# A change to a kernel

A Trainium2 kernel in raw Bass. Each change is traced through the code before it is run; then its result is given, and at the end why.

## The inputs

The reference program's inputs, by name, type and shape:

~~~text
L0_attn_x: float32 [2, 4096, 256]
L0_attn_Wq: float32 [256, 256]
L0_attn_Wk: float32 [256, 256]
L0_attn_Wv: float32 [256, 256]
L0_attn_Walpha: float32 [256, 16]
L0_attn_Wbeta: float32 [256, 16]
L0_attn_A_log: float32 [16]
L0_attn_dt_bias: float32 [16]
L0_attn_Wgate: float32 [256, 256]
L0_attn_Wout: float32 [256, 256]
L0_attn_rms_w: float32 [16]
L0_ffn_gate_w: float32 [32, 256]
L0_ffn_gate_b: float32 [32]
L0_ffn_w1: float32 [32, 257, 1024]
L0_ffn_w2: float32 [32, 1025, 256]
L0_c: float32 [2, 256]
L0_wmod: float32 [256, 1536]
L1_attn_q_w: float32 [256, 256]
L1_attn_q_b: float32 [256]
L1_attn_k_w: float32 [256, 256]
L1_attn_k_b: float32 [256]
L1_attn_v_w: float32 [256, 256]
L1_attn_v_b: float32 [256]
L1_attn_pk_w: float32 [256, 256]
L1_attn_pk_b: float32 [256]
L1_attn_pv_w: float32 [256, 256]
L1_attn_pv_b: float32 [256]
L1_ffn_gate_w: float32 [12, 256]
L1_ffn_expert_bias: float32 [12]
L1_ffn_w1: float32 [8, 512, 256]
L1_ffn_w2: float32 [8, 256, 512]
L1_c: float32 [2, 256]
L1_wmod: float32 [256, 1536]
~~~

## The kernel

This version passes the check below. Parts that the changes do not touch are left out, as marked.

~~~python
import concourse.bass as bass
from concourse import mybir
from concourse.alu_op_type import AluOpType as ALU
from contextlib import ExitStack
F32 = mybir.dt.float32
ACT = mybir.ActivationFunctionType
AX = mybir.AxisListType
AP = bass.AP
BATCH, SEQ, DIM = 2, 4096, 256
TOKENS = BATCH * SEQ
P = 128
HALVES = DIM // P
HEADS, HEAD = 16, 16
CHUNK = 16
GROUPS = TOKENS // (P * CHUNK)
GROUPS_PER_BATCH = GROUPS // BATCH
CHUNKS = TOKENS // CHUNK
MODS = 6 * DIM
MOD_SA, MOD_CA, MOD_GA, MOD_SB, MOD_CB, MOD_GB = range(6)
START = 1
def at(signals):
    return signals + START
class Semaphores:
# ... lines 24 to 29 left out
    def from_zero(self, name):
        self.unstarted.append(self.nc.alloc_semaphore(self.prefix + name))
        return self.unstarted[-1]
# ... lines 33 to 38 left out
            def _(sync):
                for s in self.all:
                    sync.sem_inc(s, START)
class Chain:
    def __init__(self, engine, sem, start=0):
        self.engine, self.sem, self.start, self.steps = engine, sem, start, 0
        self.last = (sem, start)
# ... lines 46 to 49 left out
        self.last = (self.sem, self.start + self.steps)
        return instruction.then_inc(self.sem, 1)
    def tell(self, instruction, sem, value):
        self.last = (sem, value)
# ... lines 54 to 62 left out
def build_modulation(nc, d):
    with ExitStack() as ctx:
        sb = lambda name, shape: ctx.enter_context(nc.sbuf_tensor(name, shape, F32))
        sem = Semaphores(nc, ctx, "")
        c_raw = sb("mod_c", [P, 2, HALVES * BATCH])
        c_silu = sb("mod_c_silu", [P, 2, HALVES * BATCH])
        weights = sb("mod_weights", [P, 2, HALVES, MODS])
# ... lines 70 to 93 left out
            def _(act):
                act.wait_ge(loaded, at(64))
                act.activation(c_silu[:, :, :], c_raw[:, :, :], ACT.Silu).then_inc(silued, 1)
                act.wait_ge(multiplied, at(1))
                for l in range(2):
                    ins = act.copy(rows[:, l, :], out_ps[:, l, 0:MODS])
                    ins.then_inc(copied, 1)
            @block.tensor
            def _(pe):
                pe.wait_ge(silued, at(1))
                for l in range(2):
                    for n in range(MODS // 512):
                        for k in range(HALVES):
                            mm = pe.matmul(out_ps[:, l, n * 512:(n + 1) * 512], c_silu[:, l, k * BATCH:(k + 1) * BATCH],
                                           weights[:, l, k, n * 512:(n + 1) * 512], start=(k == 0), stop=(k == HALVES - 1))
                mm.then_inc(multiplied, 1)
# ... lines 110 to 146 left out
def layernorm_scale(vec, seq, x, moments, scale_shift, tiles, rooted, rooted_value, out=None):
# ... lines 148 to 154 left out
def layernorm_steps(vec, seq, x, stats, moments, scale_shift, tiles, rooted, rooted_value, variances_ready, variances_value, out=None):
    layernorm_moments(vec, seq, x, stats, moments, scale_shift, tiles, variances_ready, variances_value)
    layernorm_scale(vec, seq, x, moments, scale_shift, tiles, rooted, rooted_value, out)
PROJ = 4 * DIM + 2 * HEADS
# ... lines 159 to 168 left out
def build_delta_chunks(nc, d, gamma_last):
# ... lines 170 to 172 left out
    with ExitStack() as ctx:
        sb = lambda name, shape: ctx.enter_context(nc.sbuf_tensor(name, shape, F32))
        ps = lambda name, shape: ctx.enter_context(nc.psum_tensor(name, shape, F32))
        sem = Semaphores(nc, ctx, "dc_")
        weights = sb("dc_weights", [P, HALVES, PROJ])
        ident = sb("dc_ident", [P, P])
# ... lines 179 to 197 left out
        last = sb("dc_last", [P, HEADS, HEAD])
# ... lines 199 to 226 left out
        with nc.Block() as block:
# ... lines 228 to 275 left out
            def _(pe):
                pe.wait_ge(consts, at(80))
                def turn(g, n):
# ... lines 279 to 542 left out
def build_state_scan(nc, d, gamma_last):
    N = TILE_CHUNKS
    with ExitStack() as ctx:
        sb = lambda name, shape: ctx.enter_context(nc.sbuf_tensor("ss_" + name, shape, F32))
        ps = lambda name, shape: ctx.enter_context(nc.psum_tensor("ss_" + name, shape, F32))
        sem = Semaphores(nc, ctx, "ss_")
        both = range(2)
        ident = sb("ident", [P, P])
# ... lines 551 to 587 left out
        with nc.Block() as block:
# ... lines 589 to 622 left out
            def _(pe):
                pe.wait_ge(consts, at(32))
                def turn(tile, i, pair):
# ... lines 626 to 718 left out
def build_delta_outputs(nc, d):
# ... lines 720 to 723 left out
    with ExitStack() as ctx:
        sb = lambda name, shape: ctx.enter_context(nc.sbuf_tensor("do_" + name, shape, F32))
        ps = lambda name, shape: ctx.enter_context(nc.psum_tensor("do_" + name, shape, F32))
        sem = Semaphores(nc, ctx, "do_")
        ident = sb("ident", [P, P])
        w_out = sb("w_out", [P, HALVES, DIM])
        rms_w = sb("rms_w", [P, HEAD])
        both = range(2)
# ... lines 732 to 743 left out
        y_ps = [ps(f"y_ps{i}", [P, 512]) for i in range(2)]
# ... lines 745 to 750 left out
        with nc.Block() as block:
# ... lines 752 to 777 left out
            def _(act):
                with act.Fori(0, GROUPS // 2) as r:
                    for parity in both:
                        g = r * 2 + parity
                        act.wait_ge(rows_in[parity], at((r + 1) * 48))
                        act.activation(gate[parity][:, :, :], gate[parity][:, :, :], ACT.Silu).then_inc(gate_silu, 1)
                        act.wait_ge(rms_ready, at(g + 1))
                        act.activation(rms[:, 1, :], rms[:, 0, :], ACT.Sqrt).then_inc(rms_rooted, 1)
                        for j in range(T):
                            act.wait_ge(turned, at(g * T + j + 1))
                            act.wait_ge(projected, at(g * T + j - 1 if j >= 2 else g * T))
                            act.copy(flat(oT[j % 2][:, :, :]), tr_ps[j % 2][:, 0:2 * P]).then_inc(oT_ready, 1)
            @block.gpsimd
            def _(pool):
                pool.wait_ge(consts, at(48))
                with pool.Fori(0, GROUPS // 2) as r:
                    for parity in both:
                        g = r * 2 + parity
                        pool.wait_ge(gate_silu, at(g + 1))
                        rows = gate[parity][:, :, :].rearrange("p t (h e) -> p (t h) e", e=HEAD)
                        pool.tensor_tensor(rows, rows, rms_w[:, :].unsqueeze(1).broadcast_to([P, T * HEADS, HEAD]), ALU.mult).then_inc(gate_scaled, 1)
# ... lines 799 to 872 left out
EXPERTS, TOP, HIDDEN = 32, 8, 1024
HC = HIDDEN // P
def build_token_choice(nc, d, merged, chosen):
    T = CHUNK
    VEC_STEPS = 41
    with ExitStack() as ctx:
        sb = lambda name, shape: ctx.enter_context(nc.sbuf_tensor("tc_" + name, shape, F32))
        ps = lambda name, shape: ctx.enter_context(nc.psum_tensor("tc_" + name, shape, F32))
        sem = Semaphores(nc, ctx, "tc_")
        ident = sb("ident", [P, P])
# ... lines 883 to 885 left out
        both = range(2)
# ... lines 887 to 900 left out
        consts, order, var_ready, rooted, h_ready, turned, hT_ready = map(sem, (
            "consts", "order", "var_ready", "rooted", "h_ready", "turned", "hT_ready"))
        routed, logits_out, peak_ready, exp_done, chosen_ready, chosen_turned, chosen_copied, summed, merged_out = map(sem, (
# ... lines 904 to 907 left out
        with nc.Block() as block:
            @block.sync
            def _(sync):
                sync.dma_start(ident[:, :], d["ident"]).then_inc(consts, 16)
                sync.dma_start(gate_w[:, :, :], d["gate0_wT"].rearrange("(k p) n -> p k n", p=P)).then_inc(consts, 16)
                sync.dma_start(gate_b[:, :], d["gate0_b"]).then_inc(consts, 16)
                for g in range(GROUPS):
                    i = g % 2
                    if g >= 2:
                        sync.wait_ge(turned, at((g - 1) * T))
                    sync.dma_start(flat(hm[i][:, :, :]), chunk_rows(d["x1"], g)).then_inc(rows_in[i], 16)
                    for n, m in enumerate((MOD_SB, MOD_CB)):
                        sync.dma_start(mod[i][:, n, :], mod_row(d, 0, g, m)).then_inc(rows_in[i], 16)
# ... lines 921 to 963 left out
            def _(act):
                act.wait_ge(consts, at(48))
                with act.Fori(0, GROUPS // 2) as r:
                    for parity in both:
# ... lines 968 to 970 left out
                        for j in range(T):
                            act.wait_ge(turned, at(g * T + j + 1))
                            act.wait_ge(routed, at(g * T + j - 1 if j >= 2 else g * T))
                            act.copy(flat(hT[j % 2][:, :, :]), tr_ps[j % 2][:, 0:2 * P]).then_inc(hT_ready, 1)
# ... lines 975 to 983 left out
                for n in range(GROUPS):
                    act.wait_ge(chosen_turned, at(n + 1))
                    act.copy(chosen_T[:, n * T:(n + 1) * T, :].rearrange("p t e -> p (t e)"), ch_ps[n % 2][:, :]).then_inc(chosen_copied, 1)
                act.wait_ge(summed, at(1))
                for b in range(BATCH):
                    for k in range(HALVES):
                        act.copy(merged[:, k, :, b], mg_ps[:, b, k, :]).then_inc(merged_out, 1)
# ... lines 991 to 1022 left out
def build_experts(nc, d, merged, expert_out):
    DEPTH = 4
    with ExitStack() as ctx:
        sb = lambda name, shape: ctx.enter_context(nc.sbuf_tensor("ex_" + name, shape, F32))
        ps = lambda name, shape: ctx.enter_context(nc.psum_tensor("ex_" + name, shape, F32))
        sem = Semaphores(nc, ctx, "ex_")
        ident = sb("ident", [P, P])
        w1 = [sb(f"w1_{i}", [P, HALVES, HIDDEN]) for i in range(DEPTH)]
        w2 = [sb(f"w2_{i}", [P, HC, DIM]) for i in range(DEPTH)]
# ... lines 1032 to 1036 left out
        rows_ready, rows_turned, picked_ready = map(sem, ("rows_ready", "rows_turned", "picked_ready"))
        passed = sem("passed")
# ... lines 1039 to 1043 left out
        consts, w1_done, h_ready, gelu_ready, w2_done, outs_ready, outs_turned, finished = map(sem, (
# ... lines 1045 to 1047 left out
        ROUNDS = EXPERTS // DEPTH
        sem.start()
        with nc.Block() as block:
            @block.sync
            def _(sync):
                sync.dma_start(ident[:, :], d["ident"]).then_inc(consts, 16)
                sync.dma_start(w1_bias[:, :, :], d["w1_bias"]).then_inc(consts, 16)
                sync.dma_start(w2_bias[:, :], d["w2_all"][:, HIDDEN, :]).then_inc(consts, 16)
                def load_w1(e, i):
                    sync.dma_start(w1[i][:, :, :], d["w1_all"][bass.ds(e, 1), 0:DIM, :].rearrange("a (k p) n -> (a p) k n", p=P)).then_inc(w1_in[i], 16)
                def load_w2(e, i):
                    sync.dma_start(w2[i][:, :, :], d["w2_all"][bass.ds(e, 1), 0:HIDDEN, :].rearrange("a (p c) n -> (a p) c n", p=P)).then_inc(w2_in[i], 16)
# ... lines 1060 to 1072 left out
            def _(pe):
                pe.wait_ge(consts, at(48))
                with pe.Fori(0, ROUNDS) as r:
                    for i in range(DEPTH + 2):
# ... lines 1077 to 1086 left out
                        if 0 < i <= DEPTH:
# ... lines 1088 to 1090 left out
                            pe.sem_inc(passed, 1)
# ... lines 1092 to 1103 left out
            def _(act):
                with act.Fori(0, ROUNDS) as r:
                    for i in range(DEPTH):
                        act.wait_ge(w1_done, at(r * DEPTH + i - 1 if i >= 2 else r * DEPTH))
                        act.copy(picked[:, i % 2, :, :], merged[:, :, bass.ds(r * DEPTH + i, 1), :].rearrange("p k a b -> p k (a b)")).then_inc(picked_ready, 1)
                    for i in range(DEPTH):
                        act.wait_ge(h_ready, at(r * DEPTH + i + 1))
                        act.wait_ge(w2_done, at(r * DEPTH + i - 1 if i >= 2 else r * DEPTH))
                        act.activation(gelu[i % 2][:, :, :], hidden[i % 2][:, :, :], ACT.Gelu).then_inc(gelu_ready, 1)
            @block.vector
            def _(vec):
                vec.wait_ge(consts, at(48))
                with vec.Fori(0, ROUNDS) as r:
                    for i in range(DEPTH + 2):
# ... lines 1118 to 1121 left out
                        if 0 < i <= DEPTH:
# ... lines 1123 to 1125 left out
                            vec.tensor_tensor(hidden[n % 2][:, :, :], h_ps[n % 2][:, :, :],
                                              spread(w1_bias[:, bass.ds(r * DEPTH + n, 1), :].rearrange("p a c -> p (a c)"), BATCH), ALU.add).then_inc(h_ready, 1)
                        if i > 1:
                            n = i - 2
                            vec.wait_ge(w2_done, at(r * DEPTH + n + 1))
                            vec.tensor_copy(outs[:, bass.ds(r * DEPTH + n, 1), :].rearrange("b a f -> b (a f)"), o_ps[n % 2][:, :]).then_inc(outs_ready, 1)
# ... lines 1132 to 1135 left out
def build_scatter(nc, d, chosen, expert_out):
    T = CHUNK
    with ExitStack() as ctx:
        sb = lambda name, shape: ctx.enter_context(nc.sbuf_tensor("sc_" + name, shape, F32))
        ps = lambda name, shape: ctx.enter_context(nc.psum_tensor("sc_" + name, shape, F32))
        sem = Semaphores(nc, ctx, "sc_")
        x = [sb(f"x{i}", [P, T, DIM]) for i in range(2)]
        gb = [sb(f"gb{i}", [P, DIM]) for i in range(2)]
        weights = [sb(f"weights{i}", [EXPERTS, P * T]) for i in range(2)]
        outs = [sb(f"outs{i}", [EXPERTS, DIM]) for i in range(2)]
        gated = [sb(f"gated{i}", [P, 2, DIM]) for i in range(2)]
        y_ps = [ps(f"y_ps{i}", [P, 2, DIM]) for i in range(2)]
        copied, summed, y_used, x_ready = map(sem, ("copied", "summed", "y_used", "x_ready"))
# ... lines 1149 to 1151 left out
        ROUNDS = GROUPS // 2
        sem.start()
        with nc.Block() as block:
            @block.sync
            def _(sync):
                with sync.Fori(0, ROUNDS) as r:
                    for i in range(2):
                        g = r * 2 + i
                        sync.wait_ge(x_out[i], at(r * 16))
                        sync.dma_start(flat(x[i][:, :, :]), chunk_rows(d["x1"], g)).then_inc(rows_in[i], 16)
                        sync.dma_start(gb[i][:, :], mod_row(d, 0, g, MOD_GB)).then_inc(rows_in[i], 16)
                    for i in range(2):
                        g = r * 2 + i
                        sync.wait_ge(x_ready, at((g + 1) * PAIRS_OF_TILES))
                        sync.dma_start(chunk_rows(d["x2"], g), flat(x[i][:, :, :])).then_inc(x_out[i], 16)
                for i in range(2):
                    sync.wait_ge(x_out[i], at(ROUNDS * 16))
            @block.scalar
            def _(act):
                with act.Fori(0, ROUNDS) as r:
                    for i in range(2):
                        g = r * 2 + i
                        act.wait_ge(summed, at(r * 2 * PAIRS_OF_TILES))
                        act.copy(weights[i][:, :], chosen[:, :, :].rearrange("e b s -> e (b s)")[:, bass.ds(g * (P * T), P * T)]).then_inc(copied, 1)
                        act.copy(outs[i][:, :], expert_out[:, bass.ds(r, 1), :].rearrange("e b f -> e (b f)")).then_inc(copied, 1)
            @block.tensor
            def _(pe):
                with pe.Fori(0, ROUNDS) as r:
                    for i in range(2):
                        g = r * 2 + i
                        pe.wait_ge(copied, at((g + 1) * 2))
                        for jj in range(PAIRS_OF_TILES):
                            n = g * PAIRS_OF_TILES + jj
                            pe.wait_ge(y_used, at(n - 1 if jj >= 2 else g * PAIRS_OF_TILES))
                            for s in range(2):
                                j = jj * 2 + s
                                mm = pe.matmul(y_ps[jj % 2][:, s, :], weights[i][:, j:P * T:T], outs[i][:, :], start=True, stop=True)
                            mm.then_inc(summed, 1)
            @block.vector
            def _(vec):
                with vec.Fori(0, ROUNDS) as r:
                    for i in range(2):
                        g = r * 2 + i
                        vec.wait_ge(rows_in[i], at((r + 1) * 32))
                        for jj in range(PAIRS_OF_TILES):
                            n = g * PAIRS_OF_TILES + jj
                            vec.wait_ge(summed, at(n + 1))
                            vec.tensor_tensor(gated[jj % 2][:, :, :], y_ps[jj % 2][:, :, :], gb[i][:, :].unsqueeze(1).broadcast_to([P, 2, DIM]), ALU.mult).then_inc(y_used, 1)
                            vec.wait_ge(y_used, at(n + 1))
                            vec.tensor_tensor(x[i][:, jj * 2:jj * 2 + 2, :], x[i][:, jj * 2:jj * 2 + 2, :], gated[jj % 2][:, :, :], ALU.add).then_inc(x_ready, 1)
# ... lines 1202 to 1206 left out
ALL_STEPS = BATCH * STEPS
NEG = -1e30
TAKEN = -3e38
FFN_EXPERTS, ALL_EXPERTS, DFF = 8, 12, 512
FC = DFF // P
TILES = TOKENS // P
PICKS = 2
SLOT_TILES = PICKS * TILES + FFN_EXPERTS
# ... lines 1215 to 1232 left out
def build_window_attention(nc, d, logits):
# ... lines 1234 to 1237 left out
    with ExitStack() as ctx:
        sb = lambda name, shape, dt=F32: ctx.enter_context(nc.sbuf_tensor("wa_" + name, shape, dt))
        ps = lambda name, shape: ctx.enter_context(nc.psum_tensor("wa_" + name, shape, F32))
        sem = Semaphores(nc, ctx, "wa_")
        ident = sb("ident", [P, P])
# ... lines 1243 to 1251 left out
        both = range(2)
# ... lines 1253 to 1288 left out
        consts, cleared, order, var_ready, rooted, h_ready = map(sem, ("consts", "cleared", "order", "var_ready", "rooted", "h_ready"))
        h_in, x_in, x_out = ([sem(f"{n}{i}") for i in both] for n in ("h_in", "x_in", "x_out"))
        turned, hT_ready, wide_done, wide_out, carried, v_done, v_used, o_done, o_used = map(sem, (
            "turned", "hT_ready", "wide_done", "wide_out", "carried", "v_done", "v_used", "o_done", "o_used"))
        products_ready, scored, sc_used, rest_ready, exp_done, near_done, probs_ready, probs_turned, probs_T_ready, x_ready = map(sem, (
            "products_ready", "scored", "sc_used", "rest_ready", "exp_done", "near_done", "probs_ready", "probs_turned", "probs_T_ready", "x_ready"))
        passed = sem("passed")
        CONSTS = 16 * 15
        CLEARED = 8
        var3_ready, rooted3, h3_ready, h3_out, h3_turned, h3T_ready, routed, logits_used, zeros_ready, zeroed = map(sem, (
            "var3_ready", "rooted3", "h3_ready", "h3_out", "h3_turned", "h3T_ready", "routed", "logits_used", "zeros_ready", "zeroed"))
        sem.start()
        with nc.Block() as block:
            @block.sync
            def _(sync):
                for tile, name in ((ident, "ident"), (ones, "ones"), (means, "means"), (nears, "nears"), (col_bias, "col_bias"),
                                   (band, "band"), (keep, "keep")):
# ... lines 1306 to 1344 left out
            def _(pe):
                pe.wait_ge(consts, at(CONSTS))
                pe.wait_ge(cleared, at(CLEARED))
                def turn(it, i):
# ... lines 1349 to 1446 left out
            def _(act):
# ... lines 1448 to 1455 left out
                def copy_h3(it):
                    for n in range(NT // 2):
                        act.wait_ge(h3_turned, at(it * (NT // 2) + n + 1))
                        act.copy(h3T[:, :, n * 2 * P:(n + 1) * 2 * P], tr_ps[:, :].rearrange("p (k t) -> p k t", k=HALVES)).then_inc(h3T_ready, 1)
                def copy_turned(it):
                    for n in range(NT // 2):
                        act.wait_ge(turned, at(it * (NT // 2) + n + 1))
                        act.copy(hT[:, :, n * 2 * P:(n + 1) * 2 * P], tr_ps[:, :].rearrange("p (k t) -> p k t", k=HALVES)).then_inc(hT_ready, 1)
                def carry(it, i):
                    act.copy(phT[:, :, 0:1], phT[:, :, STEP:STEP + 1]).then_inc(carried, 1)
                    act.copy(kT[i][:, :, 0:WINDOW], kT[1 - i][:, :, STEP:STEP + WINDOW]).then_inc(carried, 1)
# ... lines 1467 to 1482 left out
                def step(it, i, r, front, norm):
# ... lines 1484 to 1490 left out
                    for j in range(NT):
                        act.wait_ge(probs_turned, at(it * NT + j + 1))
                        act.copy(probs_T[j % 2][:, :, :].rearrange("p c q -> p (c q)"), pt_ps[:, 0:2 * P]).then_inc(probs_T_ready, 1)
# ... lines 1494 to 1505 left out
                for n in range(SLOT_TILES // ZERO_TILES):
                    rows = d["xs"][n * ZERO_TILES * P:(n + 1) * ZERO_TILES * P, :]
# ... lines 1508 to 1517 left out
                act.wait_ge(zeroed, at(SLOT_TILES // ZERO_TILES * 16))
# ... lines 1519 to 1534 left out
            def _(vec):
# ... lines 1536 to 1539 left out
                vec.sem_inc(cleared, 1)
# ... lines 1541 to 1566 left out
                def take_logits(seq, it):
                    vec.wait_ge(routed, at(it + 1))
                    seq.tell(vec.tensor_tensor(logits[:, bass.ds(it * NT, NT), :], v_ps[1][:, 0:NT * ALL_EXPERTS].rearrange("p (n e) -> p n e", n=NT),
                                               gate_b[:, :].unsqueeze(1).broadcast_to([P, NT, ALL_EXPERTS]), ALU.add), logits_used, it + 1)
                def step(it, n, r, front, norm):
# ... lines 1572 to 1574 left out
                    def choose(j):
                        i = j
                        mask = band[:, bass.ds(it, 1), :].rearrange("p a c -> p (a c)") if j == 0 else band[:, 1, :]
# ... lines 1578 to 1581 left out
                        vec.sem_inc(passed, 1)
                        seq.done(vec.max(top[i][:, 0, :], scores[i][:, :]))
                        seq.wait()
                        vec.sem_inc(passed, 1)
                        seq.done(vec.match_replace(rest[i][:, 0, :], top[i][:, 0, :], scores[i][:, :], TAKEN))
                        seq.wait()
                        vec.sem_inc(passed, 1)
# ... lines 1589 to 1593 left out
                        vec.sem_inc(passed, 1)
                        seq.tell(vec.match_replace(rest[i][:, 1, :], top[i][:, 1, :], rest[i][:, 0, :], TAKEN), rest_ready, it * NT + j + 1)
                    def weigh(j):
# ... lines 1597 to 1605 left out
                        if j == 0:
                            seq.wait()
                            seq.done(vec.tensor_tensor(one[j][:, INV:INV + 1], one[j][:, INV:INV + 1], keep[:, bass.ds(it, 1)], ALU.mult))
# ... lines 1609 to 1649 left out
                last = ALL_STEPS - 1
                seq = Chain(vec, order, ALL_STEPS * VEC_STEPS - SCALE_STEPS)
                vec.wait_ge(var3_ready, at(ALL_STEPS))
                normalize_x(seq, last, 1)
                take_logits(seq, last)
                vec.wait_ge(logits_used, at(ALL_STEPS))
def slot_rows(dram, tile):
    return dram.rearrange("(n p) f -> n p f", p=P)[bass.ds(tile, 1)].rearrange("a p f -> (a p) f")
def build_slots(nc, d, route):
    E = FFN_EXPERTS
    logits, shares, pass_w, slots, tile_expert = (route[n] for n in ("logits", "shares", "pass_w", "slots", "tile_expert"))
    with ExitStack() as ctx:
        sb = lambda name, shape, dt=F32: ctx.enter_context(nc.sbuf_tensor("sl_" + name, shape, dt))
        ps = lambda name, shape: ctx.enter_context(nc.psum_tensor("sl_" + name, shape, F32))
        sem = Semaphores(nc, ctx, "sl_")
        before = sb("before", [P, P])
        ones = sb("ones", [P, P])
        tile_starts = sb("tile_starts", [P, TILES])
        slot_tiles = sb("slot_tiles", [P, SLOT_TILES])
# ... lines 1669 to 1685 left out
        passed_ends = sb("passed_ends", [P, SLOT_TILES, E - 1])
        expert_f = sb("expert_f", [P, SLOT_TILES])
        rank_ps = ps("rank_ps", [P, TILES, E])
        total_ps = ps("total_ps", [P, TILES, E])
        consts, order, either_ready, counted, gap_ready, gap_exp, found = map(sem, (
            "consts", "order", "either_ready", "counted", "gap_ready", "gap_exp", "found"))
        sem.start()
        with nc.Block() as block:
            @block.sync
            def _(sync):
                sync.dma_start(before[:, :], d["before"]).then_inc(consts, 16)
                sync.dma_start(ones[:, :], d["ones_square"]).then_inc(consts, 16)
                sync.dma_start(tile_starts[:, :], d["tile_starts"]).then_inc(consts, 16)
                sync.dma_start(slot_tiles[:, :], d["slot_tiles"]).then_inc(consts, 16)
                sync.dma_start(numbers[:, :], d["numbers"]).then_inc(consts, 16)
            @block.scalar
            def _(act):
                act.wait_ge(gap_ready, at(1))
                act.activation(gap[:, 1, :], gap[:, 0, :], ACT.Exp).then_inc(gap_exp, 1)
            @block.tensor
            def _(pe):
                pe.wait_ge(consts, at(80))
                pe.wait_ge(either_ready, at(1))
                pe.matmul(rank_ps[:, :, :], before[:, :], either[:, :, :], start=True, stop=True)
                pe.matmul(total_ps[:, :, :], ones[:, :], either[:, :, :], start=True, stop=True).then_inc(counted, 1)
            @block.vector
            def _(vec):
# ... lines 1713 to 1789 left out
                seq.done(vec.tensor_tensor(passed_ends[:, :, :], spread(slot_tiles[:, :], E - 1), ends[:, 0:E - 1].unsqueeze(1).broadcast_to([P, SLOT_TILES, E - 1]), ALU.is_ge))
# ... lines 1791 to 1793 left out
                seq.done(vec.tensor_copy(tile_expert[:, :], expert_f[0:1, :]))
                seq.wait()
def build_dispatch(nc, d, route):
    slots = route["slots"]
    with ExitStack() as ctx:
        sb = lambda name, shape, dt=F32: ctx.enter_context(nc.sbuf_tensor("dp_" + name, shape, dt))
        sem = Semaphores(nc, ctx, "dp_")
        h = [sb(f"h{i}", [P, NT, DIM]) for i in range(2)]
        to = [[sb(f"to{i}_{n}", [P, 1], INT) for n in range(NT * PICKS)] for i in range(2)]
        h_in = [sem(f"h_in{i}") for i in range(2)]
# ... lines 1804 to 1810 stand in the diff
            @block.sync
            def _(sync):
                with sync.Fori(0, ROUNDS) as r:
                    for i in range(2):
                        sync.wait_ge(gone[i], at(r))
                        sync.dma_start(h[i][:, :, :], step_rows(d["h3"], r * 2 + i)).then_inc(h_in[i], 16)
# ... lines 1817 to 1824 stand in the diff
                with vec.Fori(0, ROUNDS) as r:
                    for i in range(2):
                        vec.wait_ge(gone[i], at(r))
                        for k in range(PICKS):
                            for j in range(NT):
                                vec.tensor_copy(to[i][k * NT + j][:, :], slots[:, k, bass.ds((r * 2 + i) * NT + j, 1)]).then_inc(to_ready, 1)
            @block.gpsimd
            def _(pool):
                with pool.Fori(0, ROUNDS) as r:
                    for i in range(2):
                        pool.wait_ge(h_in[i], at((r + 1) * 16))
                        pool.wait_ge(to_ready, at((r * 2 + i + 1) * (NT * PICKS)))
                        pool.sem_inc(passed, 1)
                        for k in range(PICKS):
                            for j in range(NT):
                                pool.indirect_dma_start(d["xs"], bass.IndirectOffsetOnAxis(ap=to[i][k * NT + j][:, :], axis=0), h[i][:, j, :], None,
                                                        bounds_check=SLOTS - 1, oob_is_err=False).then_inc(sent[i], 16)
                    for i in range(2):
                        pool.wait_ge(sent[i], (r + 1) * (NT * PICKS * 16))
# ... lines 1844 to 1969 stand in the diff
    with ExitStack() as ctx:
        sb = lambda name, shape, dt=F32: ctx.enter_context(nc.sbuf_tensor("cb_" + name, shape, dt))
        sem = Semaphores(nc, ctx, "cb_")
        both = range(2)
        gb = [sb(f"gb{i}", [P, DIM]) for i in both]
        x = [sb(f"x{i}", [P, NT, DIM]) for i in both]
        h = [sb(f"h{i}", [P, NT, DIM]) for i in both]
        y = [sb(f"y{i}", [P, PICKS * NT, DIM]) for i in both]
        share = [sb(f"share{i}", [P, PICKS + 1, NT]) for i in both]
        to = [[sb(f"to{i}_{n}", [P, 1], INT) for n in range(NT * PICKS)] for i in both]
        cleared, order, to_ready, passed = map(sem, ("cleared", "order", "to_ready", "passed"))
        rows_in = [sem(f"rows_in{i}") for i in both]
        fetched = [sem.from_zero(f"fetched{i}") for i in both]
        x_ready = [sem(f"x_ready{i}") for i in both]
        x_out = [sem(f"x_out{i}") for i in both]
        ROUNDS = ALL_STEPS // 2
        sem.start()
        with nc.Block() as block:
            @block.sync
            def _(sync):
                with sync.Fori(0, ROUNDS) as r:
                    for i in both:
                        sync.wait_ge(x_out[i], at(r * 16))
                        sync.dma_start(x[i][:, :, :], step_rows(d["x3"], r * 2 + i)).then_inc(rows_in[i], 16)
                        sync.dma_start(h[i][:, :, :], step_rows(d["h3"], r * 2 + i)).then_inc(rows_in[i], 16)
                        sync.dma_start(gb[i][:, :], step_mod(d, r * 2 + i, MOD_GB)).then_inc(rows_in[i], 16)
                    for i in both:
                        sync.wait_ge(x_ready[i], at(r + 1))
                        sync.dma_start(step_rows(d["out"], r * 2 + i), x[i][:, :, :]).then_inc(x_out[i], 16)
                for i in both:
                    sync.wait_ge(x_out[i], at(ROUNDS * 16))
            @block.gpsimd
            def _(pool):
                pool.wait_ge(cleared, at(2))
                with pool.Fori(0, ROUNDS) as r:
                    for i in both:
                        pool.wait_ge(to_ready, at((r * 2 + i + 1) * (NT * PICKS)))
                        pool.sem_inc(passed, 1)
                        for k in range(PICKS):
                            for j in range(NT):
                                pool.indirect_dma_start(y[i][:, k * NT + j, :], None, d["ys"], bass.IndirectOffsetOnAxis(ap=to[i][k * NT + j][:, :], axis=0),
                                                        bounds_check=SLOTS - 1, oob_is_err=False).then_inc(fetched[i], 16)
            @block.vector
            def _(vec):
                for i in both:
                    vec.memset(y[i][:, :, :], 0.0).then_inc(cleared, 1)
                def prepare(seq, step, i, done):
                    vec.wait_ge(x_ready[i], at(done))
                    tiles = bass.ds(step * NT, NT)
                    for k in range(PICKS):
                        for j in range(NT):
                            vec.tensor_copy(to[i][k * NT + j][:, :], slots[:, k, bass.ds(step * NT + j, 1)]).then_inc(to_ready, 1)
# ... lines 2022 to 2041 left out
                with vec.Fori(0, ROUNDS - 1) as r:
                    seq = Chain(vec, order, r * VEC_STEPS + 2 * PREPARE_STEPS)
                    for i in both:
                        combine(seq, r, i)
                        prepare(seq, r * 2 + 2 + i, i, r + 1)
                    assert seq.steps == VEC_STEPS, seq.steps
                seq = Chain(vec, order, (ROUNDS - 1) * VEC_STEPS + 2 * PREPARE_STEPS)
                for i in both:
                    combine(seq, ROUNDS - 1, i)
def build_mixture(nc, d, logits):
    with ExitStack() as ctx:
        sb = lambda name, shape, dt=F32: ctx.enter_context(nc.sbuf_tensor("mx_" + name, shape, dt))
# ... lines 2054 to 2060 stand in the diff
        build_slot_experts(nc, d, route)
        build_combine(nc, d, route)
def build_program(nc, d):
    build_modulation(nc, d)
    with nc.sbuf_tensor("gamma_last", [P, HALVES, CHUNKS], F32) as gamma_last:
        build_delta_chunks(nc, d, gamma_last)
        build_state_scan(nc, d, gamma_last)
    build_delta_outputs(nc, d)
# ... lines 2069 to 2075 left out
    with nc.sbuf_tensor("logits", [P, TILES, ALL_EXPERTS], F32) as logits:
        build_window_attention(nc, d, logits)
        build_mixture(nc, d, logits)
def constants():
# ... lines 2080 to 2088 left out
    tables = {
        "ident": np.eye(P),
# ... lines 2091 to 2101 left out
        "slot_tiles": np.tile(np.arange(SLOT_TILES), (P, 1)),
# ... lines 2103 to 2105 left out
def kernel(**inputs):
# ... lines 2107 to 2112 left out
    layouts = {
# ... lines 2114 to 2126 left out
        "ffn1_w1T": a["L1_ffn_w1"].transpose(0, 2, 1), "ffn1_w2T": a["L1_ffn_w2"].transpose(0, 2, 1),
# ... lines 2128 to 2135 left out
    scratch = {
# ... lines 2137 to 2139 left out
        "xs": (SLOTS, DIM), "ys": (SLOTS, DIM),
# ... lines 2141 to 2147 left out
~~~

## The check

Each version is built for the chip and then run in the instruction-level simulator with its race detector on. The run must end, and the outputs must be finite and agree with the reference within bounds. A version can fail by a data race, a semaphore race, a deadlock, NaN or inf, wrong values, a read of memory that it has not written, or a refusal by the build. The simulator fills memory that was never written with NaN and refuses most reads of bytes that still belong to an earlier tile.

## Change 1, to the kernel above

~~~diff
--- before.py
+++ after.py
@@ -1804,7 +1804,7 @@
         sent = [sem.from_zero(f"sent{i}") for i in range(2)]
         gone = [sem(f"gone{i}") for i in range(2)]
         to_ready, passed, weights_in = sem("to_ready"), sem("passed"), sem("weights_in")
-        w1, w2 = route["w1"], route["w2"]
+        weights, W1 = route["weights"], HALVES * DFF
         ROUNDS = ALL_STEPS // 2
         sem.start()
         with nc.Block() as block:
@@ -1817,8 +1817,8 @@
             @block.scalar
             def _(act):
                 for e in range(FFN_EXPERTS):
-                    act.dma_start(w1[:, e, :].rearrange("p (k f) -> p k f", k=HALVES), d["ffn1_w1T"][e].rearrange("(k p) f -> p k f", p=P)).then_inc(weights_in, 16)
-                    act.dma_start(w2[:, e, :].rearrange("p (c f) -> p c f", c=FC), d["ffn1_w2T"][e].rearrange("(c p) f -> p c f", p=P)).then_inc(weights_in, 16)
+                    act.dma_start(weights[:, e, 0:W1].rearrange("p (k f) -> p k f", k=HALVES), d["ffn1_w1T"][e].rearrange("(k p) f -> p k f", p=P)).then_inc(weights_in, 16)
+                    act.dma_start(weights[:, e, W1:].rearrange("p (c f) -> p c f", c=FC), d["ffn1_w2T"][e].rearrange("(c p) f -> p c f", p=P)).then_inc(weights_in, 16)
                 act.wait_ge(weights_in, at(16 * 2 * FFN_EXPERTS))
             @block.vector
             def _(vec):
@@ -1844,126 +1844,138 @@
                         pool.sem_inc(gone[i], 1)
 def build_slot_experts(nc, d, route):
     tile_expert = route["tile_expert"]
-    N = 2
+    AHEAD = 2
     with ExitStack() as ctx:
         sb = lambda name, shape, dt=F32: ctx.enter_context(nc.sbuf_tensor("se_" + name, shape, dt))
         ps = lambda name, shape: ctx.enter_context(nc.psum_tensor("se_" + name, shape, F32))
         sem = Semaphores(nc, ctx, "se_")
+        both = range(2)
         ident = sb("ident", [P, P])
-        w1, w2 = route["w1"], route["w2"]
-        xs = [[sb(f"xs{i}_{n}", [P, DIM]) for n in range(N)] for i in range(2)]
-        xT = [sb(f"xT{n}", [P, HALVES, P]) for n in range(N)]
-        act1 = [sb(f"act1_{n}", [P, DFF]) for n in range(N)]
-        aT = [sb(f"aT{n}", [P, FC, P]) for n in range(N)]
-        y = [[sb(f"y{i}_{n}", [P, DIM]) for n in range(N)] for i in range(2)]
-        xt_ps = [ps(f"xt_ps{n}", [P, HALVES * P]) for n in range(N)]
-        up_ps = [ps(f"up_ps{n}", [P, DFF]) for n in range(N)]
-        at_ps = [ps(f"at_ps{n}", [P, FC * P]) for n in range(N)]
-        y_ps = [ps(f"y_ps{n}", [P, DIM]) for n in range(N)]
+        weights = route["weights"]
+        xs = [sb(f"xs{i}", [P, DIM]) for i in range(2 * AHEAD)]
+        w = [sb(f"w{i}", [P, 2 * HALVES * DFF]) for i in both]
+        xT = [sb(f"xT{i}", [P, HALVES, P]) for i in both]
+        aT = [sb(f"aT{i}", [P, FC, P]) for i in both]
+        y = [sb(f"y{i}", [P, DIM]) for i in both]
+        xt_ps = [ps(f"xt_ps{i}", [P, 512]) for i in both]
+        up_ps = [ps(f"up_ps{i}", [P, FC * P]) for i in both]
+        y_ps = [ps(f"y_ps{i}", [P, 512]) for i in both]
         consts = sem("consts")
-        xs_in = [sem(f"xs_in{i}") for i in range(2)]
-        y_out = [sem.from_zero(f"y_out{i}") for i in range(2)]
-        y_gone = [sem(f"y_gone{i}") for i in range(2)]
-        x_turned, xT_ready, up_done, act_ready, a_turned, aT_ready, down_done, y_ready = map(sem, (
-            "x_turned", "xT_ready", "up_done", "act_ready", "a_turned", "aT_ready", "down_done", "y_ready"))
-        both = range(2)
-        ROUNDS = SLOT_TILES // (2 * N)
+        xs_in = [sem(f"xs_in{i}") for i in range(2 * AHEAD)]
+        y_out = [sem(f"y_out{i}") for i in both]
+        x_turned, xT_ready, w_ready, up_done, act_ready, down_done, y_ready, passed = map(sem, (
+            "x_turned", "xT_ready", "w_ready", "up_done", "act_ready", "down_done", "y_ready", "passed"))
+        ROUNDS = SLOT_TILES // (2 * AHEAD)
+        def two_before(engine, signal, tile):
+            if not (isinstance(tile, int) and tile < 2):
+                engine.wait_ge(signal, at(tile - 1))
         sem.start()
         with nc.Block() as block:
             @block.sync
             def _(sync):
                 sync.dma_start(ident[:, :], d["ident"]).then_inc(consts, 16)
-                with sync.Fori(0, ROUNDS) as r:
-                    for i in range(2):
-                        for n in range(N):
-                            sync.wait_ge(x_turned, at((r * 2 + i) * N - N + n + 1 if i > 0 else r * (2 * N)))
-                            sync.dma_start(xs[i][n][:, :], slot_rows(d["xs"], (r * 2 + i) * N + n)).then_inc(xs_in[i], 16)
+                for i in range(2 * AHEAD):
+                    sync.dma_start(xs[i][:, :], slot_rows(d["xs"], i)).then_inc(xs_in[i], 16)
+                def round_of(r, more):
+                    for i in range(2 * AHEAD):
+                        tile = r * (2 * AHEAD) + i
+                        if more:
+                            sync.wait_ge(x_turned, at(tile + 1))
+                            sync.dma_start(xs[i][:, :], slot_rows(d["xs"], tile + 2 * AHEAD)).then_inc(xs_in[i], 16)
+                        sync.wait_ge(y_ready, at(tile + 1))
+                        sync.dma_start(slot_rows(d["ys"], tile), y[i % 2][:, :]).then_inc(y_out[i % 2], 16)
+                round_of(0, True)
+                with sync.Fori(1, ROUNDS - 1) as r:
+                    round_of(r, True)
+                round_of(ROUNDS - 1, False)
+                for i in both:
+                    sync.wait_ge(y_out[i], at(16 * SLOT_TILES // 2))
             @block.tensor
             def _(pe):
                 pe.wait_ge(consts, at(16))
-                def experts_of(turn):
-                    return [pe.value_load(tile_expert[0:1, bass.ds(turn + n, 1)], min_val=0, max_val=FFN_EXPERTS - 1) for n in range(N)]
-                def turn_rows(turn, i, used):
-                    pe.wait_ge(xs_in[i], at(used * (16 * N)))
-                    for n in range(N):
-                        pe.wait_ge(xT_ready, at(turn))
+                def turn_rows(tile, i, r):
+                    pe.wait_ge(xs_in[i % (2 * AHEAD)], at((r + 1) * 16))
+                    two_before(pe, xT_ready, tile)
+                    for k in range(HALVES):
+                        mm = pe.transpose(xt_ps[i % 2][:, k * P:(k + 1) * P], xs[i % (2 * AHEAD)][:, k * P:(k + 1) * P], ident[:, :])
+                    mm.then_inc(x_turned, 1)
+                def up(tile, i):
+                    pe.wait_ge(w_ready, at(tile + 1))
+                    pe.wait_ge(xT_ready, at(tile + 1))
+                    two_before(pe, act_ready, tile)
+                    for c in range(FC):
                         for k in range(HALVES):
-                            mm = pe.transpose(xt_ps[n][:, k * P:(k + 1) * P], xs[i][n][:, k * P:(k + 1) * P], ident[:, :])
-                        mm.then_inc(x_turned, 1)
-                def up(turn):
-                    experts = experts_of(turn)
-                    for n in range(N):
-                        pe.wait_ge(xT_ready, at(turn + n + 1))
-                        pe.wait_ge(act_ready, at(turn))
-                        for k in range(HALVES):
-                            mm = pe.matmul(up_ps[n][:, :], xT[n][:, k, :], w1[:, bass.ds(experts[n], 1), k * DFF:(k + 1) * DFF].rearrange("p a f -> p (a f)"),
+                            mm = pe.matmul(up_ps[i % 2][:, c * P:(c + 1) * P], w[i % 2][:, k * DFF + c * P:k * DFF + (c + 1) * P], xT[i % 2][:, k, :],
                                            start=(k == 0), stop=(k == HALVES - 1))
-                        mm.then_inc(up_done, 1)
-                def turn_hidden(turn):
-                    for n in range(N):
-                        pe.wait_ge(act_ready, at(turn + n + 1))
-                        pe.wait_ge(aT_ready, at(turn))
-                        for c in range(FC):
-                            mm = pe.transpose(at_ps[n][:, c * P:(c + 1) * P], act1[n][:, c * P:(c + 1) * P], ident[:, :])
-                        mm.then_inc(a_turned, 1)
-                def down(turn):
-                    experts = experts_of(turn)
-                    for n in range(N):
-                        pe.wait_ge(aT_ready, at(turn + n + 1))
-                        pe.wait_ge(y_ready, at(turn))
-                        for c in range(FC):
-                            mm = pe.matmul(y_ps[n][:, :], aT[n][:, c, :], w2[:, bass.ds(experts[n], 1), c * DIM:(c + 1) * DIM].rearrange("p a f -> p (a f)"),
-                                           start=(c == 0), stop=(c == FC - 1))
-                        mm.then_inc(down_done, 1)
+                    mm.then_inc(up_done, 1)
+                def down(tile, i):
+                    pe.wait_ge(act_ready, at(tile + 1))
+                    two_before(pe, y_ready, tile)
+                    for c in range(FC):
+                        mm = pe.matmul(y_ps[i % 2][:, 0:DIM], aT[i % 2][:, c, :], w[i % 2][:, HALVES * DFF + c * DIM:HALVES * DFF + (c + 1) * DIM],
+                                       start=(c == 0), stop=(c == FC - 1))
+                    mm.then_inc(down_done, 1)
                 def round_of(r, last):
-                    for i in both:
-                        turn, more = (r * 2 + i) * N, not (last and i == 1)
-                        turn_hidden(turn)
-                        if more:
-                            turn_rows(turn + N, 1 - i, r + 1 + i)
-                        down(turn)
-                        if more:
-                            up(turn + N)
-                turn_rows(0, 0, 1)
-                up(0)
-                with pe.Fori(0, ROUNDS - 1) as r:
-                    round_of(r, last=False)
-                round_of(ROUNDS - 1, last=True)
+                    for i in range(2 * AHEAD):
+                        tile = r * (2 * AHEAD) + i
+                        if not last or i + 2 < 2 * AHEAD:
+                            turn_rows(tile + 2, i + 2, r + (i + 2) // (2 * AHEAD))
+                        if not last or i + 1 < 2 * AHEAD:
+                            up(tile + 1, i + 1)
+                        down(tile, i)
+                turn_rows(0, 0, 0)
+                turn_rows(1, 1, 0)
+                up(0, 0)
+                round_of(0, False)
+                with pe.Fori(1, ROUNDS - 1) as r:
+                    round_of(r, False)
+                round_of(ROUNDS - 1, True)
             @block.scalar
             def _(act):
-                with act.Fori(0, ROUNDS) as r:
-                    for i in both:
-                        turn = (r * 2 + i) * N
-                        for n in range(N):
-                            act.wait_ge(x_turned, at(turn + n + 1))
-                            act.wait_ge(up_done, at(turn))
-                            act.copy(xT[n][:, :, :].rearrange("p k t -> p (k t)"), xt_ps[n][:, :]).then_inc(xT_ready, 1)
-                        for n in range(N):
-                            act.wait_ge(up_done, at(turn + n + 1))
-                            act.wait_ge(a_turned, at(turn))
-                            act.activation(act1[n][:, :], up_ps[n][:, :], ACT.Silu).then_inc(act_ready, 1)
+                def copy_xT(tile, i):
+                    act.wait_ge(x_turned, at(tile + 1))
+                    two_before(act, up_done, tile)
+                    act.copy(xT[i % 2][:, :, :].rearrange("p k t -> p (k t)"), xt_ps[i % 2][:, 0:HALVES * P]).then_inc(xT_ready, 1)
+                def silu(tile, i):
+                    act.wait_ge(up_done, at(tile + 1))
+                    two_before(act, down_done, tile)
+                    act.activation(aT[i % 2][:, :, :].rearrange("p c t -> p (c t)"), up_ps[i % 2][:, :], ACT.Silu).then_inc(act_ready, 1)
+                def round_of(r, last):
+                    for i in range(2 * AHEAD):
+                        tile = r * (2 * AHEAD) + i
+                        silu(tile, i)
+                        if not last or i + 2 < 2 * AHEAD:
+                            copy_xT(tile + 2, i + 2)
+                copy_xT(0, 0)
+                copy_xT(1, 1)
+                round_of(0, False)
+                with act.Fori(1, ROUNDS - 1) as r:
+                    round_of(r, False)
+                round_of(ROUNDS - 1, True)
             @block.vector
             def _(vec):
-                with vec.Fori(0, ROUNDS) as r:
-                    for i in range(2):
-                        turn = (r * 2 + i) * N
-                        for n in range(N):
-                            vec.wait_ge(a_turned, at(turn + n + 1))
-                            vec.wait_ge(down_done, at(turn))
-                            vec.tensor_copy(aT[n][:, :, :].rearrange("p c t -> p (c t)"), at_ps[n][:, :]).then_inc(aT_ready, 1)
-                        for n in range(N):
-                            vec.wait_ge(y_gone[i], at(r))
-                            vec.wait_ge(down_done, at(turn + n + 1))
-                            vec.tensor_copy(y[i][n][:, :], y_ps[n][:, :]).then_inc(y_ready, 1)
-            @block.gpsimd
-            def _(pool):
-                with pool.Fori(0, ROUNDS) as r:
-                    for i in range(2):
-                        for n in range(N):
-                            pool.wait_ge(y_ready, at((r * 2 + i) * N + n + 1))
-                            pool.dma_start(slot_rows(d["ys"], (r * 2 + i) * N + n), y[i][n][:, :]).then_inc(y_out[i], 16)
-                        pool.wait_ge(y_out[i], (r + 1) * (16 * N))
-                        pool.sem_inc(y_gone[i], 1)
+                def take_weights(tile, i):
+                    expert = vec.value_load(tile_expert[0:1, bass.ds(tile, 1)], min_val=0, max_val=FFN_EXPERTS - 1)
+                    two_before(vec, down_done, tile)
+                    vec.sem_inc(passed, 1)
+                    vec.tensor_copy(w[i % 2][:, :], weights[:, bass.ds(expert, 1), :].rearrange("p a f -> p (a f)")).then_inc(w_ready, 1)
+                def take_y(tile, i, r):
+                    vec.wait_ge(down_done, at(tile + 1))
+                    if not (isinstance(tile, int) and tile < 2):
+                        vec.wait_ge(y_out[i % 2], at((r * AHEAD + i // 2) * 16))
+                    vec.tensor_copy(y[i % 2][:, :], y_ps[i % 2][:, 0:DIM]).then_inc(y_ready, 1)
+                def round_of(r, last):
+                    for i in range(2 * AHEAD):
+                        tile = r * (2 * AHEAD) + i
+                        take_y(tile, i, r)
+                        if not last or i + 2 < 2 * AHEAD:
+                            take_weights(tile + 2, i + 2)
+                take_weights(0, 0)
+                take_weights(1, 1)
+                round_of(0, False)
+                with vec.Fori(1, ROUNDS - 1) as r:
+                    round_of(r, False)
+                round_of(ROUNDS - 1, True)
 def build_combine(nc, d, route):
     slots, shares, pass_w = route["slots"], route["shares"], route["pass_w"]
     VEC_STEPS, PREPARE_STEPS = 30, 2
@@ -2054,7 +2066,7 @@
         route = {
             "logits": logits, "shares": sb("shares", [P, PICKS, TILES]), "pass_w": sb("pass_w", [P, TILES]),
             "slots": sb("slots", [P, PICKS, TILES], INT), "tile_expert": sb("tile_expert", [1, SLOT_TILES], INT),
-            "w1": sb("w1", [P, FFN_EXPERTS, HALVES * DFF]), "w2": sb("w2", [P, FFN_EXPERTS, FC * DIM]),
+            "weights": sb("weights", [P, FFN_EXPERTS, 2 * HALVES * DFF]),
         }
         build_slots(nc, d, route)
         build_dispatch(nc, d, route)
~~~

### Trace

1. The diff, in order.
 - Dispatch names: `w1, w2` become `weights, W1 = HALVES * DFF`, so W1 = 1024.
 - Dispatch loads: the ACT queue fills `weights[:, e, 0:W1]` and `weights[:, e, W1:]`, still counted on `weights_in`.
 - Expert buffers: four `xs`, and two each of `w`, `xT`, `aT` and `y`. `act1` and `at_ps` go. PSUM holds two each of `xt_ps`, `up_ps` and `y_ps`.
 - Semaphores: four `xs_in`; `y_out` started rather than from zero; `w_ready` and `passed` added; `y_gone`, `a_turned` and `aT_ready` removed.
 - Sync takes over the stores. PE produces the hidden layer already transposed. ACT writes `aT`. Vector copies expert weights and `y`. The gpsimd block is removed.
 - Mixture: one `weights` tensor of `[P, 8, 2048]`.

2. Shapes and space. FC * DIM = 4 * 256 = 1024 = HALVES * DFF, so each half of a 2048-element row holds one matrix, and `W1:` has 1024 elements. The shared tensor is 8 * 2048 * 4 = 64 KiB, the same as the two old ones. The phase's own buffers per partition are xs 4, w 16, xT 2, aT 4, y 2 and ident 0.5, so 28.5 KiB. With 64 KiB of weights and 3 KiB of logits this is far below the roughly 208 KiB usable. PSUM is six tiles of at most 2 KiB, or six banks of eight. The semaphore count is 1 + 4 + 2 + 8 = 15; before it was 1 + 2 + 2 + 2 + 8 = 15.

3. Does the new hidden product mean the same thing? The stationary operand is `w[:, k*DFF + c*P : ...]`, [d, f]; the moving one is `xT[:, k, :]`, [d, token]. The output is [f, token] in `up_ps` columns c*128 to c*128+127. `aT[p, c, t]` is therefore the activated hidden unit c*128+p of token t. Down uses `aT[:, c, :]` as stationary, [f, token], against `w[:, 1024 + c*256 : 1024 + (c+1)*256]`. The dispatch load `"(c p) f -> p c f"` puts row c*128+p exactly there. Output is [token, DIM]. The algebra agrees with the removed transposes.

4. Four groups share an `up_ps` bank. Does a later `start` damage an earlier group? The Trainium skill's PSUM page says a first matmul clears the bank's written bits but not its data. Loops run c outside and k inside, so group c has received both k products before group c+1 starts. No group is resumed.

5. Loop coverage. SLOT_TILES = 2*64 + 8 = 136, ROUNDS = 34. PE turns rows 0 and 1, then 33 full rounds of 4, then 2 in the last: 136. `up` runs 1 + 132 + 3 = 136; `down` runs 136. ACT copies 2 + 132 + 2 and activates 136. Vector takes weights 2 + 132 + 2 and y 136. Sync loads 4 + 33*4 = 136, the last being tile 32*4 + 3 + 4 = 135. Nothing runs out of bounds.

6. `xs` reuse. Tile 4 goes into `xs[0]` after `sync.wait_ge(x_turned, at(tile + 1))` with tile 0, and the increment sits on the last transpose. PE waits `xs_in[i % 4] >= at((r + 1) * 16)`. For i = 2 in round r it calls `turn_rows(tile + 2, i + 2, r + 1)`, giving slot 0 and count (r+2)*16, the load of tile 4r+4. Could two loads fill one count together? Each slot's next load follows the transpose that waited for its previous one, so only one is in flight.

7. `two_before` waits for `at(tile - 1)`, meaning tiles 0 to tile-2 have signalled.
 - `turn_rows(2)`: xT_ready 1, so ACT has emptied `xt_ps[0]`.
 - `copy_xT(2)`: up_done 1, so PE has read `xT[0]`.
 - `up(2)`: act_ready 1, so `up_ps[0]` is empty.
 - `silu(2)`: down_done 1, so `aT[0]` has been read.
 - `down(2)`: y_ready 1, so `y_ps[0]` is empty.
 
 A middle tile 70 waits for 69 signals, tiles 0 to 68; tile 135 waits for 134. Only tiles 0 and 1 skip, and their buffers have no earlier user in this phase.

8. The new `w` buffer: who writes it before its first read, and can it be overwritten early? `take_weights(0, 0)` writes `w[0]`, and `up` waits `w_ready >= at(tile + 1)`. `take_weights(2)` waits down_done 1. Up 0 was issued before down 0, and the skill's TensorE page says matmuls complete in program order, so both halves of `w[0]` have been read. The later `down` is covered by the wait for `w_ready` in the earlier `up`. The source was fully loaded in dispatch behind `act.wait_ge(weights_in, at(16 * 2 * FFN_EXPERTS))`.

9. The expert index now comes from `vec.value_load` on `tile_expert`, written in the slots phase by `seq.done(vec.tensor_copy(tile_expert...))` followed by `seq.wait()`. Its bounds 0 and 7 match the eight experts. There are 12 static load sites on Vector, against 16 on PE before, so register use does not obviously rise. `passed` is only incremented and no printed line of the phase waits on it.

10. `y` and its stores. Tile t waits `y_out[t % 2] >= at((r * 2 + i // 2) * 16)`, and r*2 + i//2 = t//2, the number of earlier stores of that parity. Tile 2 waits 16, tile 3 waits 16, tile 135 waits 67*16. The next store of that parity needs this copy's `y_ready`, so only one is in flight and the count cannot be mixed. The final waits are 16*136//2 = 1088 = 68*16 on each, so combine finds `ys` landed. This replaces the removed gpsimd waits on `y_out` and the `y_gone` signals. A started semaphore on a sync DMA matches `x_out` in combine.

11. Can the orders deadlock? PE runs turn t+2, up t+1, down t. Up t+1 needs weights t+1, which Vector issues after `take_y(t-1)`; that needs down t-1, already issued, and store t-3. Sync reaches store t-3 after y_ready t-2 and x_turned t-2, both earlier. Turn t+2 needs its load from sync iteration t-2, which lies behind store t-3 only. Copy t+1 on ACT follows silu t-1, which needs up t-1 and down t-3. Down t needs silu t, which needs copy t and up t, both earlier. At t = 0 the prologue supplies turns 0 and 1 and up 0. No cycle appears, and the last round only drops work.

12. Engine rules. ACT and Vector read PSUM and write SBUF in fp32; PE writes PSUM, 128 or 256 columns per matmul. The weight copy is SBUF to SBUF, with one input. Ping-pong PSUM tiles occupy separate banks, and the waits of step 7 keep a bank's next writer behind its earlier reader.

13. Weighing. No fault was found. The riskiest new access is Vector's overwrite of `w[i % 2]` while PE may still read it; `two_before(vec, down_done, tile)` closes it. A smaller doubt is the register-addressed copy on Vector after `value_load`, whose builder handling is not printed. The forecast is that the version passes.

Verdict before the run: it passes the check (chance of passing: 88 in 100).

### Result

The version passed the check. It also gave the right result on a Trainium2 chip.

## Why change 1 passed

A near version deadlocked:

~~~text
DeadlockException: Deadlock detected!
simulate(): machine quiescent with 5 timeline(s) still parked — deadlock:
  Core 0: PE waits for DVE, DVE waits for PE.
  The program has branches, so an instruction said to be still to come may never run.
  Core 0: PE is stuck at I-14725 (EventSemaphore, just before kernel.py:1904): se_w_ready (Sem109) is 2 and must be >= 3. DVE I-14988 (TensorCopy, kernel.py:1955) would add 1, but comes 2 instructions after I-14987, where DVE is stuck; 6 more instructions would add to it.
[cut]
~~~

From that version to this one (the hunks that bear on the fault; 8 others are left out):

~~~diff
--- before.py
+++ after.py
@@ -1867,4 +1867,7 @@
             "x_turned", "xT_ready", "w_ready", "up_done", "act_ready", "down_done", "y_ready", "passed"))
         ROUNDS = SLOT_TILES // (2 * AHEAD)
+        def two_before(engine, signal, tile):
+            if not (isinstance(tile, int) and tile < 2):
+                engine.wait_ge(signal, at(tile - 1))
         sem.start()
         with nc.Block() as block:
@@ -1951,10 +1957,11 @@
                 def take_weights(tile, i):
                     expert = vec.value_load(tile_expert[0:1, bass.ds(tile, 1)], min_val=0, max_val=FFN_EXPERTS - 1)
-                    vec.wait_ge(down_done, at(tile - 1 if i >= 2 else tile))
+                    two_before(vec, down_done, tile)
                     vec.sem_inc(passed, 1)
                     vec.tensor_copy(w[i % 2][:, :], weights[:, bass.ds(expert, 1), :].rearrange("p a f -> p (a f)")).then_inc(w_ready, 1)
                 def take_y(tile, i, r):
                     vec.wait_ge(down_done, at(tile + 1))
-                    vec.wait_ge(y_out[i % 2], at((r * AHEAD + i // 2) * 16))
+                    if not (isinstance(tile, int) and tile < 2):
+                        vec.wait_ge(y_out[i % 2], at((r * AHEAD + i // 2) * 16))
                     vec.tensor_copy(y[i % 2][:, :], y_ps[i % 2][:, 0:DIM]).then_inc(y_ready, 1)
                 def round_of(r, last):
~~~

The weakest place is the start. PE runs `up(tile + 1, i + 1)` before `down(tile, i)`, so `up(1, 1)` needs the weights of tile 1 while no `down` has yet run. Vector therefore has to fill `w[1]` with no wait on `down_done`. `two_before` allows this: tile 1 is a Python int below 2, and `w[1]` has no earlier user in the phase.

The near version had `vec.wait_ge(down_done, at(tile - 1 if i >= 2 else tile))`. For `take_weights(1, 1)` that is `at(1)`, value 2, which only `down(0, 0)` can supply. PE reaches that after `up(1, 1)`, whose `pe.wait_ge(w_ready, at(tile + 1))` needs 3. The message shows this state: `se_w_ready` is 2 and must be >= 3, and the adding TensorCopy comes 2 instructions after the stuck I-14987, that is, the wait, `sem_inc(passed, 1)`, then the copy. It does not print the semaphore on which DVE is stuck; `down_done` follows from the code.

From tile 2 on, the wait counts tiles 0 to tile-2, which frees the buffer of the same parity and leaves PE its one-tile lead. The deciding rule comes from the code: a wait placed ahead of a producer must not need work that the consumer does later.

The trace in hindsight. The forecast was right. Steps 7 and 11 decided it. Step 7 states correctly that only tiles 0 and 1 skip and why that is safe, but not that tile 1 must skip. Step 11 walks the middle of the loop well. Its start, "the prologue supplies turns 0 and 1 and up 0", leaves out `take_weights(1, 1)`, the one point where the near version stopped.

Step 11 is false in "lies behind store t-3 only": the load of tile t+2 also waits `x_turned, at(tile + 1)` in iteration t-2, for the transpose of tile t-2. That transpose is earlier on PE, so no cycle follows.

Step 13 left open the register-addressed copy after `value_load`; the pass and the chip run settle it for this kernel.

To carry over. When a pipeline is deepened so that one engine starts tile t+1 before it finishes tile t, trace the prologue's waits for tiles 0 and 1 separately: a buffer-free wait placed ahead of work that the start of tile 1 needs must not need the finish of tile 0 if that finish comes after the start of tile 1.
